# A change to a kernel

A Trainium2 kernel in Tile. Each change is traced through the code before it is run; then its result is given, and at the end why.

## The inputs

From the reference program:

~~~python
kernel_name = 'mk_cond_resid_d4_seqx_r2_8e0f27'
~~~

The reference program's inputs, by name, type and shape:

~~~text
x: float32 [4, 1024, 512]
cond_1024: float32 [4, 512]
L0_cond_Wx: float32 [512, 512]
L0_cond_Wh: float32 [512, 512]
L0_cond_b: float32 [512]
L1_cond_conv_b: float32 [512]
L1_cond_Wp: float32 [512, 128]
L1_cond_bp: float32 [128]
L1_cond_Ws: float32 [512, 64]
L1_cond_bs: float32 [64]
L1_cond_A_log: float32 [64]
L1_cond_dt_log: float32 [64]
L1_cond_Wo: float32 [64, 512]
L1_cond_bo: float32 [512]
L2_cond_Wx: float32 [512, 2048]
L2_cond_Wh: float32 [512, 2048]
L2_cond_b: float32 [2048]
L3_cond_base_layer: float32 [512, 512]
L3_cond_w1: float32 [512, 512]
L3_cond_b1: float32 [512]
L3_cond_w2: float32 [512, 8192]
L3_cond_b2: float32 [8192]
L3_cond_ln_g: float32 [512]
L3_cond_ln_b: float32 [512]
~~~

## The kernel

This version passes the check below.

~~~python
from contextlib import ExitStack
import concourse.bass as bass
import concourse.tile as tile
from concourse import mybir
from concourse._compat import with_exitstack
from concourse.masks import make_identity
F32 = mybir.dt.float32
BF16 = mybir.dt.bfloat16
AF = mybir.ActivationFunctionType
ALU = mybir.AluOpType
PSUM = bass.MemoryType.PSUM
P = 128
B, T, D = 4, 1024, 512
KC = D // P
TC = 32
NCHUNK = T // TC
TOK = TC * B
CT = 32
TAPS = B
NG = 4 * KC
NS = 64
RANK = 8
WR = 2
W2_BUFS = 4
NP = 3
EPS = 1e-5
XBUFS = 3
UNROLL = 12
LOOPED = 25
SERIES = [1.0 / (2 * n + 1) for n in range(1, 8)]
@with_exitstack
def cond_resid_kernel(ctx: ExitStack, tc: tile.TileContext, a: dict, out: bass.AP):
    nc = tc.nc
    ctx.enter_context(tc.manual_schedule())
    const = ctx.enter_context(tc.tile_pool(name="const", bufs=1))
    state = ctx.enter_context(tc.tile_pool(name="state", bufs=1))
    work = ctx.enter_context(tc.tile_pool(name="work", bufs=1))
    small = ctx.enter_context(tc.tile_pool(name="small", bufs=2))
    psum = ctx.enter_context(tc.tile_pool(name="psum", bufs=1, space=PSUM))
    def load(pool, name, shape, src, eng):
        t = pool.tile(shape, F32, name=name, tag=name)
        eng.dma_start(out=t, in_=src)
        return t
    def quads(eng, dst, src):
        for j in range(4):
            eng.dma_start(out=dst[CT * j : CT * (j + 1)], in_=src[j])
    def load_rows(pool, name, src, n, eng):
        t = pool.tile([P, KC, n], F32, name=name, tag=name)
        quads(eng, t, src.rearrange("(j c q) n -> j q c n", j=4, c=KC))
        return t
    def load_vec(pool, name, src, m, eng):
        t = pool.tile([P, m, KC], F32, name=name, tag=name)
        quads(eng, t, src)
        return t
    xin = [state.tile([P, KC, TC, B], F32, name=f"xin{i}", tag=f"xin{i}") for i in range(XBUFS)]
    xw0 = [state.tile([P, KC, TC, B], F32, name=f"xw0{i}", tag=f"xw0{i}") for i in range(2)]
    h0 = [state.tile([P, KC, TC, B], F32, name=f"h0{i}", tag=f"h0{i}") for i in range(2)]
    x2 = [state.tile([P, KC, TC, B], F32, name=f"x2{i}", tag=f"x2{i}") for i in range(2)]
    xw2 = [state.tile([P, 4, KC, TC, B], F32, name=f"xw2{i}", tag=f"xw2{i}") for i in range(2)]
    h2 = [state.tile([P, KC, TC, NP, B], F32, name=f"h2{i}", tag=f"h2{i}") for i in range(2)]
    def turns(n, name, shape):
        return [state.tile(shape, F32, name=f"{name}{i}", tag=f"{name}{i}") for i in range(n)]
    tt2 = [turns(2, f"tt2{m}", [P, 4, 2, B + CT]) for m in range(2)]
    gc = [turns(4, f"gc{m}", [P, 5, 2, B]) for m in range(2)]
    prod = [turns(2, f"prod{m}", [P, 2, 2, B]) for m in range(2)]
    th2 = [turns(4, f"th2{m}", [P, 2, B]) for m in range(2)]
    tt0 = turns(1, "tt0", [P, KC, CT])
    pre0 = turns(2, "pre0", [P, KC, B])
    x1 = state.tile([P, KC, 3 + TC, B], F32, name="x1", tag="x1")
    s1 = state.tile([NS, B], F32, name="s1", tag="s1")
    def load_x(c, src):
        quads(nc.sync, xin[c % XBUFS].rearrange("p c t b -> p c (t b)"),
              src.rearrange("(c q) (j n) -> j q c n", c=KC, j=4))
    columns = lambda name: a[name].rearrange("(c q) j -> j q c", c=KC).unsqueeze(2)
    b0 = load_vec(const, "b0", a["b0"].rearrange("j (c q) -> j q c", q=CT).unsqueeze(2), 1, nc.scalar)
    condT = const.tile([P, KC, B], F32, name="condT", tag="condT")
    quads(nc.scalar, condT, a["condT"].rearrange("(c q) j b -> j q c b", c=KC))
    load_x(0, a["xT"][0])
    wx0 = load_rows(const, "wx0", a["Wx0"], D, nc.sync)
    wh0 = load_rows(const, "wh0", a["Wh0"], D, nc.scalar)
    prep_ctx = ExitStack()
    prep = prep_ctx.enter_context(tc.tile_pool(name="prep", bufs=1))
    vec = load(const, "vec", [P, 4], a["vec"], nc.gpsimd)
    ln_g = load_vec(prep, "ln_g", columns("ln_gT"), 1, nc.gpsimd)
    ln_b = load_vec(prep, "ln_b", columns("ln_bT"), 1, nc.gpsimd)
    bm1 = load(prep, "bm1", [P, KC], a["bm1T"], nc.gpsimd)
    bm2 = load(prep, "bm2", [P, 2, KC, RANK], a["bm2T"], nc.gpsimd)
    conv_b = load_vec(const, "conv_b", columns("conv_bT"), 1, nc.gpsimd)
    bo = load_vec(const, "bo", a["bo"].rearrange("j (c q) -> j q c", q=CT).unsqueeze(2), 1, nc.gpsimd)
    b2 = const.tile([P, 4, KC], F32, name="b2", tag="b2")
    for g in range(4):
        quads(nc.gpsimd, b2[:, g], a["b2"].rearrange("(g j) (c q) -> g j q c", g=4, q=CT)[g])
    load_x(1, a["xT"][1])
    load_x(2, a["xT"][2])
    layer = const.tile([P, B, KC, D], F32, name="layer", tag="layer")
    for c in (1, 0, 2, 3):
        quads(nc.sync, layer[:, c], a["Wh2"].rearrange("(j c q) (g n) -> j c q g n", j=4, c=KC, g=4)[:, c])
    wh2 = [const.tile([P, KC, 4 * D], BF16, name=f"wh2{i}", tag=f"wh2{i}") for i in range(NP)]
    wp = const.tile([P, TAPS, KC, 2 * NS], F32, name="wp", tag="wp")
    quads(nc.sync, wp[:, TAPS - 1], a["Wp"].rearrange("(j c q) n -> j q c n", j=4, c=KC))
    ws = load_rows(const, "ws", a["Ws"], NS, nc.sync)
    wo = load(const, "wo", [NS, D], a["Wo"], nc.sync)
    wx2 = load_rows(const, "wx2", a["Wx2"], 4 * D, nc.sync)
    w1 = layer[:, 1]
    base = layer[:, B - 1]
    w2 = {}
    def load_w2(j):
        n = j % W2_BUFS
        w = layer[:, 2 * (n // 2), 2 * (n % 2) : 2 * (n % 2) + 2].rearrange("p a n -> p (a n)")
        w2[j] = w.rearrange("p (r k n) -> p r k n", r=WR, k=KC)
        nc.sync.dma_start(out=w, in_=a["w2T"][j])
    NW2 = 2 * KC * RANK // WR
    def load_late():
        quads(nc.sync, w1, a["w1"].rearrange("(j c q) n -> j q c n", j=4, c=KC))
        for j in range(W2_BUFS):
            load_w2(j)
        quads(nc.sync, base, a["base"].rearrange("(j c q) n -> j q c n", j=4, c=KC))
    def upper(x):
        return x.bitcast(BF16)[..., 1::2]
    def split(h, n):
        nc.vector.tensor_tensor(h[:, :, n], h[:, :, n - 1], upper(h[:, :, n - 1]), ALU.subtract)
    ident = const.tile([P, P], F32, name="ident", tag="ident")
    make_identity(nc, ident)
    for h in h0:
        nc.vector.memset(h[:, :, TC - 1, :], 0.0)
    nc.vector.tensor_copy(h0[1][:, :, TC - 1, :], condT)
    nc.vector.tensor_scalar(h2[1][:, :, TC - 1, 0, :], condT, 2.0, None, ALU.mult)
    for n in range(1, NP):
        split(h2[1][:, :, TC - 1], n)
    for m in range(2):
        nc.vector.memset(gc[m][0][:, 4], 0.0)
    nc.vector.memset(x1[:, :, 0:3, :], 0.0)
    nc.vector.memset(s1, 0.0)
    acc0 = psum.tile([P, P], F32, name="acc0", tag="acc0")
    acc2 = [psum.tile([P, 2 * P], F32, name=f"acc2{i}", tag=f"acc2{i}") for i in range(2)]
    for t in (acc0, *acc2):
        nc.vector.memset(t, 0.0)
    def softplus_parts(dst, z, n, tag, cut=1):
        def tmp(what):
            return small.tile([NS, n], F32, name=f"{tag}{what}", tag=f"{tag}{what}", bufs=1)
        e, u, w, p = (tmp(x) for x in "euwp")
        v = nc.vector
        jobs = [
            lambda: v.scalar_tensor_tensor(e, z, -1.0, z, ALU.mult, ALU.min),
            lambda: nc.scalar.activation(e, e, AF.Exp),
            lambda: v.tensor_scalar(u, e, 2.0, None, ALU.add),
        ]
        for q in range(cut):
            cols = slice(q * n // cut, (q + 1) * n // cut)
            jobs.append(lambda cols=cols: v.reciprocal(u[:, cols], u[:, cols]))
        jobs += [
            lambda: v.tensor_mul(u, u, e),
            lambda: v.tensor_mul(w, u, u),
            lambda: v.tensor_scalar(p, w, 2.0 * SERIES[-1], None, ALU.mult),
        ]
        for s in SERIES[-2::-1]:
            jobs.append(lambda s=s: v.scalar_tensor_tensor(p, p, 2.0 * s, w, ALU.add, ALU.mult))
        jobs += [
            lambda: v.scalar_tensor_tensor(p, p, 2.0, u, ALU.add, ALU.mult),
            lambda: v.scalar_tensor_tensor(dst, z, 0.0, p, ALU.max, ALU.add),
        ]
        return jobs
    sp = const.tile([NS, 2], F32, name="sp", tag="sp")
    dt = sp[:, 1:2]
    dec1 = const.tile([NS, 1], F32, name="dec1", tag="dec1")
    decay = const.tile([NS, TC], F32, name="decay", tag="decay")
    def prepare_decay():
        for f in softplus_parts(sp, vec[:NS, 2:4], 2, "p"):
            f()
        nc.vector.tensor_mul(dec1, sp[:, 0:1], dt)
        nc.vector.tensor_scalar(dec1, dec1, -1.0, 1.0, ALU.mult, ALU.add)
        nc.vector.tensor_copy(decay, dec1.to_broadcast([NS, TC]))
    def fold_conv():
        whole = wp[:, TAPS - 1]
        ps = bank("pp", [P, 1])
        for k in range(KC):
            nc.tensor.matmul(ps, whole[:, k], conv_b[:, 0, k : k + 1], start=(k == 0), stop=(k == KC - 1))
        nc.vector.tensor_add(vec[:, 0:1], vec[:, 0:1], ps)
        for tap in range(TAPS):
            for k in range(KC):
                nc.gpsimd.tensor_scalar(wp[:, tap, k], whole[:, k], condT[:, k, tap : tap + 1], None, ALU.mult)
    b2s = const.tile([P, 4, KC], F32, name="b2s", tag="b2s")
    def scale_b2():
        nc.vector.tensor_scalar(b2s[:, 0:3], b2[:, 0:3], 0.5, None, ALU.mult)
        nc.vector.tensor_copy(b2s[:, 3], b2[:, 3])
    def split_wh2(k, g):
        w, scale, cols = layer[:, k, g], 0.5 if g == 3 else 0.25, slice(g * D, (g + 1) * D)
        part = [x[:, k, cols] for x in wh2]
        left = xw2[1][:, 2 + g % 2].rearrange("p c t b -> p (c t b)")
        def first():
            nc.scalar.activation(part[0], upper(w), AF.Copy, scale=scale)
            nc.vector.scalar_tensor_tensor(left, w, scale, part[0], ALU.mult, ALU.subtract)
        def second():
            nc.scalar.copy(part[1], upper(left))
            nc.vector.tensor_tensor(part[2], left, part[1], ALU.subtract)
        return first, second
    def bank(name, shape, tag="fill", bufs=2):
        return psum.tile(shape, F32, name=name, tag=tag, bufs=bufs)
    def project(dst, w, x, c0, bias, scale):
        ps = bank("proj", [P, TOK])
        def mm():
            for k in range(KC):
                nc.tensor.matmul(ps, w[:, k, c0 : c0 + P], x[:, k], start=(k == 0), stop=(k == KC - 1))
        def end():
            nc.scalar.activation(dst, ps, AF.Identity, bias=bias, scale=scale)
        return mm, end
    def project0(c, m):
        return project(
            xw0[c % 2][:, m].rearrange("p t b -> p (t b)"), wx0, xin[c % XBUFS], P * m, b0[:, 0, m : m + 1], 1.0
        )
    def project2(c, g, m):
        return project(
            xw2[c % 2][:, g, m].rearrange("p t b -> p (t b)"), wx2, x2[c % 2], g * D + P * m,
            b2s[:, g, m : m + 1], 1.0 if g == 3 else 0.5,
        )
    def rnn_mm(c, t):
        h = h0[c % 2] if t else h0[(c - 1) % 2]
        for k in range(KC):
            for j in range(4):
                nc.tensor.matmul(
                    acc0[CT * j : CT * j + B, :],
                    h[:, k, (t - 1) % TC, :], wh0[:, k, j * P : (j + 1) * P],
                    start=(k == 0), stop=(k == KC - 1),
                )
    def rnn_pre(c, t):
        tt, pre = tt0[0], pre0[t % 2]
        nc.vector.transpose(tt.rearrange("p c b -> p (c b)"), acc0)
        nc.vector.tensor_add(pre, xw0[c % 2][:, :, t, :], tt[:, :, :B])
    def rnn_h(c, t):
        nc.scalar.activation(h0[c % 2][:, :, t, :], pre0[t % 2], AF.Tanh)
    def lstm_mm(c, t, kh, mh, ks=(0, 1)):
        h = h2[c % 2] if t else h2[(c - 1) % 2]
        for k in (2 * kh + x for x in ks):
            parts = upper(h[:, k, (t - 1) % TC].rearrange("p s b -> p (s b)"))
            for n in range(NP):
                w = wh2[n][:, k].rearrange("p (g n) -> p g n", g=4)
                for j in range(4):
                    n0 = P * j + 2 * CT * mh
                    nc.tensor.matmul(
                        acc2[mh][CT * j : CT * j + NP * B, :], parts, w[:, :, n0 : n0 + 2 * CT],
                        start=(k == 0 and n == 0), stop=(k == KC - 1 and n == NP - 1),
                    )
    def lstm_input(c, t, m):
        nc.scalar.copy(tt2[m][t % 2][:, :, :, :B], xw2[c % 2][:, :, 2 * m : 2 * m + 2, t, :])
    class Half:
        def __init__(self, c, t, m):
            self.m, self.tt, self.gc, self.th = m, tt2[m][t % 2], gc[m][t % 4], th2[m][t % 4]
            self.prod, self.c = prod[m][t % 2], gc[m][(t + 1) % 4][:, 4]
            self.out = h2[c % 2][:, 2 * m : 2 * m + 2, t]
        def transpose(self):
            nc.vector.transpose(
                self.tt[:, :, :, B:].rearrange("p g c b -> p (g c) b"), acc2[self.m]
            )
        def sum(self):
            nc.vector.tensor_reduce(
                self.gc[:, :4].rearrange("p g c b -> p (g c) b"),
                self.tt[:, :, :, : (1 + NP) * B].rearrange("p g c (s b) -> p (g c) b s", b=B),
                axis=mybir.AxisListType.X, op=ALU.add,
            )
        def gates(self):
            nc.scalar.activation(self.gc[:, :4], self.gc[:, :4], AF.Tanh)
        def products(self):
            nc.vector.scalar_tensor_tensor(
                self.prod, self.gc[:, 0:2], 1.0, self.gc[:, 3:5], ALU.add, ALU.mult
            )
        def cell(self):
            nc.vector.scalar_tensor_tensor(
                self.c, self.prod[:, 1], 0.5, self.prod[:, 0], ALU.mult, ALU.add
            )
        def tanh(self):
            nc.scalar.activation(self.th, self.c, AF.Tanh, scale=0.5)
        def h(self):
            nc.vector.scalar_tensor_tensor(
                self.out[:, :, 0], self.gc[:, 2], 1.0, self.th, ALU.add, ALU.mult
            )
        def split(self, n):
            split(self.out, n)
    def ssm_jobs(c):
        x, h, po = xin[c % XBUFS], h0[c % 2], {}
        v, act = nc.vector, nc.scalar
        def sm(name):
            return small.tile([NS, TOK], F32, name=name, tag=name, bufs=1)
        jobs = [
            (m // 2, ("gap", "end")[m % 2], lambda m=m: v.tensor_add(x1[:, m, 3:, :], x[:, m], h[:, m]))
            for m in range(KC)
        ]
        pb = bank("pb", [P, 2, TOK], tag="pb", bufs=1)
        def taps(k):
            for tap in range(TAPS):
                nc.tensor.matmul(
                    pb[:, 0, :], wp[:, tap, k], x1[:, k, tap : tap + TC, :],
                    start=(tap == 0 and k == 0), stop=(tap == TAPS - 1 and k == KC - 1),
                )
        def skip():
            for k in range(KC):
                nc.tensor.matmul(
                    pb[:NS, 1, :], ws[:, k], x1[:, k, 3:, :], start=(k == 0), stop=(k == KC - 1)
                )
        cg, z, e, u, w, p = (sm(n) for n in ("cg", "z", "e", "u", "w", "p"))
        bt, vv, y = z, e, w
        v3, y3 = (t.rearrange("p (t b) -> p t b", b=B) for t in (vv, y))
        y_last = y3[:, TC - 1, :]
        jobs += [(1 + k, "pe", lambda k=k: taps(k)) for k in range(KC)]
        jobs.append((5, "pe", skip))
        def turn(n):
            cols = slice(n * TOK // 4, (n + 1) * TOK // 4)
            v.reciprocal(u[:, cols], u[:, cols])
        jobs += [
            (4, "end", lambda: act.activation(z, pb[:NS, 0, :], AF.Identity, bias=vec[:NS, 0:1])),
            (4, "end", lambda: act.activation(e, pb[:NS, 0, :], AF.Abs, bias=vec[:NS, 0:1])),
            (5, "end", lambda: act.activation(e, e, AF.Exp, scale=-1.0)),
            (5, "end", lambda: act.activation(u, e, AF.Copy, bias=2.0)),
            (6, "end", lambda: act.activation(cg, pb[NS:, 0, :], AF.Tanh, bias=vec[NS:, 0:1])),
            (7, "end", lambda: v.tensor_mul(u, u, e)),
            (7, "end", lambda: v.tensor_mul(w, u, u)),
            (7, "end", lambda: act.activation(p, w, AF.Copy, scale=2.0 * SERIES[-1])),
            (12, "end", lambda: act.copy(s1, y_last)),
        ]
        chain = [lambda q=q: v.scalar_tensor_tensor(p, p, 2.0 * q, w, ALU.add, ALU.mult) for q in SERIES[-2::-1]]
        chain += [
            lambda: v.scalar_tensor_tensor(p, p, 2.0, u, ALU.add, ALU.mult),
            lambda: v.scalar_tensor_tensor(bt, z, 0.0, p, ALU.max, ALU.add),
            lambda: v.scalar_tensor_tensor(vv, pb[:NS, 1, :], vec[:NS, 1:2], bt, ALU.add, ALU.mult),
        ]
        for b in range(B):
            chain.append(lambda b=b: v.tensor_tensor_scan(
                y3[:, :, b], decay, v3[:, :, b], s1[:, b : b + 1], ALU.mult, ALU.add
            ))
        chain += [
            lambda: v.scalar_tensor_tensor(y, y, dt, cg, ALU.mult, ALU.mult),
        ]
        place = lambda n: ("gap", "end", "end")[n % 3]
        jobs += [(6 + n // 3, place(n), lambda n=n: turn(n)) for n in range(4)]
        jobs += [(8 + n // 3, place(n), f) for n, f in enumerate(chain)]
        def out_mm():
            po[0] = bank("ssm_out", [P, KC, TOK], tag="po", bufs=1)
            for m in range(KC):
                nc.tensor.matmul(po[0][:, m, :], wo[:, P * m : P * (m + 1)], y, start=True, stop=True)
        def x2_end(m):
            v.scalar_tensor_tensor(
                x2[c % 2][:, m].rearrange("p t b -> p (t b)"), po[0][:, m, :], bo[:, 0, m : m + 1],
                x1[:, m, 3:, :].rearrange("p t b -> p (t b)"), ALU.add, ALU.add,
            )
        jobs += [
            (13, "pe", out_mm),
            *((13 + m // 2, "end", lambda m=m: x2_end(m)) for m in range(KC)),
            (14, "end", lambda: act.copy(x1[:, :, 0:3, :], x1[:, :, TC : TC + 3, :])),
        ]
        return jobs
    hid = prep.tile([P, KC, B], F32, name="hid", tag="hid")
    xab = xw2[1][:, 0:2].rearrange("p g c t b -> p (g c t b)").rearrange(
        "p (h b r) -> p h b r", b=B, r=32
    )
    nc.gpsimd.memset(xab, 0.0)
    xr = w1.rearrange("p k (a r n) -> p (k a) r n", a=2, n=P // 2).rearrange(
        "p (h d) r n -> p h d r n", h=2
    )
    raw = [work.tile([P, D], F32, name=f"raw{i}", tag=x) for i, x in enumerate(("x3", "x4"))]
    for r in raw:
        nc.gpsimd.memset(r, 0.0)
    def adapt_norm():
        nc.vector.tensor_copy(
            xab[:, :, :, :RANK],
            bm2.rearrange("p h k r -> p (h k) r").unsqueeze(2).to_broadcast([P, 2 * KC, B, RANK]),
        )
        ones = xw2[1][:, 2, 0].rearrange("p t b -> p (t b)")
        nc.vector.memset(ones, 1.0 / D)
        ps = bank("pp", [P, KC, B])
        for k in range(KC):
            nc.tensor.matmul(ps[:, 0, :], ones, condT[:, k, :], start=(k == 0), stop=(k == KC - 1))
        mean = prep.tile([P, B], F32, name="mean", tag="mean")
        nc.vector.tensor_copy(mean, ps[:, 0, :])
        xc = prep.tile([P, KC, B], F32, name="xc", tag="xc")
        nc.vector.tensor_tensor(
            xc, condT, mean.unsqueeze(1).to_broadcast([P, KC, B]), ALU.subtract
        )
        sq = prep.tile([P, KC, B], F32, name="sq", tag="sq")
        nc.vector.tensor_mul(sq, xc, xc)
        ps = bank("pp", [P, KC, B])
        for k in range(KC):
            nc.tensor.matmul(ps[:, 0, :], ones, sq[:, k, :], start=(k == 0), stop=(k == KC - 1))
        rstd = prep.tile([P, B], F32, name="rstd", tag="rstd")
        nc.vector.tensor_scalar(rstd, ps[:, 0, :], EPS, None, ALU.add)
        nc.scalar.activation(rstd, rstd, AF.Sqrt)
        nc.vector.reciprocal(rstd, rstd)
        ae = prep.tile([P, KC, B], F32, name="ae", tag="ae")
        nc.vector.tensor_mul(ae, xc, rstd.unsqueeze(1).to_broadcast([P, KC, B]))
        for k in range(KC):
            nc.vector.tensor_scalar(
                ae[:, k], ae[:, k], ln_g[:, 0, k : k + 1], ln_b[:, 0, k : k + 1], ALU.mult, ALU.add
            )
        return ae
    def adapt_hidden():
        ae = adapt_norm()
        ps = bank("pp", [P, P])
        nc.vector.memset(ps, 0.0)
        for k in range(KC):
            w = w1[:, k].rearrange("p (m j q) -> p j m q", j=4, q=CT)
            for j in range(4):
                nc.tensor.matmul(
                    ps[CT * j : CT * j + B, :], ae[:, k, :], w[:, j],
                    start=(k == 0), stop=(k == KC - 1),
                )
        tt = prep.tile([P, KC, CT], F32, name="tth", tag="tth")
        nc.vector.transpose(tt.rearrange("p c b -> p (c b)"), ps)
        nc.vector.tensor_add(hid, tt[:, :, :B], bm1.unsqueeze(2).to_broadcast([P, KC, B]))
        nc.scalar.activation(hid, hid, AF.Gelu)
    def adapt_w2(j):
        half, hd, rg = j // (KC * RANK // WR), j // (RANK // WR) % KC, j % (RANK // WR)
        ps = bank("pp", [P, P // 2])
        for k in range(KC):
            for t in range(4):
                n0 = P // 2 * (t % 2)
                nc.tensor.matmul(
                    ps[CT * t : CT * t + B, :], hid[:, k, :], w2[j][:, t // 2, k, n0 : n0 + P // 2],
                    start=(k == 0), stop=(k == KC - 1),
                )
        for t in range(4):
            nc.vector.tensor_copy(xr[CT * t : CT * t + B, half, hd, rg], ps[CT * t : CT * t + B, :])
        if j + W2_BUFS < NW2:
            load_w2(j + W2_BUFS)
    def adapt_gather(half):
        for t in range(4):
            for g in range(RANK // WR):
                nc.gpsimd.dma_start(
                    out=raw[half].rearrange("(b r) n -> b r n", r=32)[:, WR * g + t // 2].rearrange(
                        "b (d h n) -> b h d n", d=KC, h=2
                    )[:, t % 2],
                    in_=xr[CT * t : CT * t + B, half, :, g],
                )
    xt = [prep.tile([P, D], F32, name=f"xt{i}", tag=f"xt{i}") for i in range(2)]
    turned = [xt[0].rearrange("p (c j q) -> p j c q", j=4, q=CT), xt[1].rearrange("p (j c q) -> p j c q", j=4, q=CT)]
    plain = lambda x: x.rearrange("p (j c q) -> p j c q", j=4, q=CT)
    def adapt_bias(half):
        pt = bank("pt", [P, D])
        for k in range(KC):
            nc.tensor.transpose(
                pt[:, k * P : (k + 1) * P], xab[:, half * KC + k].rearrange("p b r -> p (b r)"), ident
            )
        nc.vector.tensor_copy(turned[half], plain(pt))
    def adapt_sum(half):
        nc.vector.tensor_add(turned[half], turned[half], plain(raw[half]))
    def adapt_layer(b, k):
        r = slice(32 * b, 32 * b + RANK)
        pl = bank("pl", [P, D])
        nc.tensor.matmul(pl, xt[0][r, k * P : (k + 1) * P], xt[1][r], start=True, stop=True)
        nc.vector.tensor_add(layer[:, b, k, :], base[:, k, :], pl)
    def base_identity():
        for c in range(KC):
            for j in range(4):
                n0 = P * j + CT * c
                q = slice(CT * j, CT * (j + 1))
                nc.vector.scalar_tensor_tensor(
                    base[q, c, n0 : n0 + CT], ident[q, q], 2.0, base[q, c, n0 : n0 + CT],
                    ALU.mult, ALU.add,
                )
    early = {(-2, 0): [scale_b2], (-2, 30): [fold_conv], (-1, 0): [adapt_hidden], (0, 0): [base_identity]}
    def at(c, t, f):
        early.setdefault((c, t), []).append(f)
    late = None
    for n in range(4 * KC):
        first, second = split_wh2((1, 0, 2, 3)[n // 4], n % 4)
        t = 4 + 3 * n // 2
        if late:
            at(-2, t, late)
        at(-2, t, first)
        late = second
    at(-2, 29, late)
    at(-2, 30, load_late)
    for j in range(NW2):
        half = j // (NW2 // 2)
        c, t = (-1, 2 * j + 1) if half == 0 else (0, j - NW2 // 2)
        at(c, t, lambda j=j: adapt_w2(j))
        if j % (NW2 // 2) == NW2 // 2 - 1:
            at(c, t, lambda half=half: adapt_gather(half))
    for half in range(2):
        at(-1, 2 + 2 * half, lambda half=half: adapt_bias(half))
        at(0, 19, lambda half=half: adapt_sum(half))
    for b in range(B):
        for k in range(KC):
            at(0, 20 + (b * KC + k) * 3 // 4, lambda b=b, k=k: adapt_layer(b, k))
    def adapt_jobs(c, dst):
        x3 = work.tile([P, KC, B, TC], F32, name="x3", tag="x3")
        ps = bank("ada", [P, D], tag="ada", bufs=1)
        def add(m):
            nc.vector.scalar_tensor_tensor(
                x3[:, m].rearrange("p b t -> p t b"), h2[c % 2][:, m, :, 0], 0.5, x2[c % 2][:, m],
                ALU.mult, ALU.add,
            )
        def mm(k):
            for b in range(B):
                nc.tensor.matmul(
                    ps[TC * b : TC * (b + 1), :], x3[:, k, b, :], layer[:, b, k, :],
                    start=(k == 0), stop=(k == KC - 1),
                )
        def end():
            x4 = work.tile([P, D], F32, name="x4", tag="x4")
            nc.scalar.copy(x4, ps)
            for b in range(B):
                nc.sync.dma_start(out=dst(b), in_=x4[TC * b : TC * (b + 1), :])
        jobs = [(2 + m, "end", lambda m=m: add(m)) for m in range(KC)]
        jobs += [(6 + k, "pe", lambda k=k: mm(k)) for k in range(KC)]
        return jobs + [(5 + KC, "end", end)]
    def do_pass(c, src=None, dst=None, lstm=True, rnn=True, ssm=True, last=False):
        jobs = []
        if dst is not None:
            jobs += adapt_jobs(c - 1, dst)
        if ssm:
            jobs += ssm_jobs(c + 1)
        if src is not None:
            jobs.append((2, "end", lambda: load_x(c + 4, src)))
        if rnn and c + 3 < NCHUNK:
            for m in range(KC):
                mm, end = project0(c + 3, m)
                jobs += [((0, 10, 11, 12)[m], "pe", mm), ((0, 10, 11, 12)[m], "end", end)]
        if ssm:
            for g in range(4):
                for m in range(KC):
                    mm, end = project2(c + 1, g, m)
                    jobs += [(15 + 4 * g + m, "pe", mm), (15 + 4 * g + m, "end", end)]
        def do(t, place):
            for slot, where, f in jobs:
                if (slot, where) == (t, place):
                    f()
        for t in range(TC):
            if lstm:
                A, Bh = Half(c, t, 0), Half(c, t, 1)
                lstm_mm(c, t, 0, 0)
                lstm_mm(c, t, 0, 1, (0,))
                lstm_mm(c, t, 1, 0)
                lstm_mm(c, t, 0, 1, (1,))
                lstm_mm(c, t, 1, 1)
            do(t, "pe")
            if rnn:
                rnn_mm(c + 2, t)
            if lstm:
                A.transpose()
                A.sum()
                Bh.transpose()
                A.gates()
                A.products()
                A.cell()
                Bh.sum()
                A.tanh()
                A.h()
                A.split(1)
                Bh.gates()
                Bh.products()
                A.split(2)
                Bh.cell()
            do(t, "gap")
            if lstm:
                if not (last and t == TC - 1):
                    for m in range(2):
                        lstm_input(c if t + 1 < TC else c + 1, (t + 1) % TC, m)
                Bh.tanh()
                Bh.h()
                Bh.split(1)
                Bh.split(2)
            if rnn:
                rnn_pre(c + 2, t)
                rnn_h(c + 2, t)
            for f in early.pop((c, t), ()) if dst is None else ():
                f()
            do(t, "end")
    for m in range(KC):
        mm, end = project0(0, m)
        mm()
        end()
    prepare_decay()
    do_pass(-2, lstm=False, ssm=False)
    do_pass(-1, src=a["xT"][3], lstm=False)
    for m in range(2):
        lstm_input(0, 0, m)
    do_pass(0, src=a["xT"][4])
    assert not early
    prep_ctx.close()
    def dst(c):
        return lambda b: out[b, bass.ds(c * TC, TC), :]
    with tc.For_i(1, LOOPED, UNROLL) as i:
        for u in range(UNROLL):
            do_pass(
                1 + u, src=a["xT"][bass.ds(i + (u + 4), 1)].rearrange("c p n -> (c p) n"),
                dst=dst(i + (u - 1)),
            )
    for c in range(LOOPED, NCHUNK):
        do_pass(
            c, src=a["xT"][c + 4] if c + 4 < NCHUNK else None, dst=dst(c - 1), rnn=c + 2 < NCHUNK,
            ssm=c + 1 < NCHUNK, last=c + 1 == NCHUNK,
        )
    for _, _, f in adapt_jobs(NCHUNK - 1, dst(NCHUNK - 1)):
        f()
def kernel(**inputs):
    import concourse.bacc as _bacc
    import numpy as _np
    from concourse.bass_utils import run_bass_kernel_spmd as _run
    src = {k: _np.asarray(v) for k, v in inputs.items()}
    def permuted(w):
        n = w.shape[0]
        return w.reshape(n, -1, 4, KC, CT).transpose(0, 1, 3, 2, 4).reshape(n, -1)
    def chunks(v):
        return v.reshape(KC, P).T
    x = src["x"].reshape(B, NCHUNK, TC, KC, P)
    w2 = src["L3_cond_w2"].reshape(KC, P, 2, KC, P, RANK // WR, WR)
    bm2 = src["L3_cond_b2"].reshape(2, KC, P, RANK)
    half = [src["L1_cond_bs"], src["L1_cond_A_log"], src["L1_cond_dt_log"]]
    vec = [src["L1_cond_bp"], *(_np.concatenate([x, _np.zeros_like(x)]) for x in half)]
    laid = {
        "xT": x.transpose(1, 4, 3, 2, 0).reshape(NCHUNK, P, KC * TOK),
        "condT": src["cond_1024"].reshape(B, KC, P).transpose(2, 1, 0),
        "Wx0": permuted(src["L0_cond_Wx"]),
        "Wh0": src["L0_cond_Wh"],
        "b0": src["L0_cond_b"].reshape(KC, P),
        "conv_bT": chunks(src["L1_cond_conv_b"]),
        "Wp": src["L1_cond_Wp"],
        "Ws": src["L1_cond_Ws"],
        "Wo": permuted(src["L1_cond_Wo"]),
        "vec": _np.stack(vec, axis=1),
        "bo": src["L1_cond_bo"].reshape(KC, P),
        "Wx2": permuted(src["L2_cond_Wx"]),
        "Wh2": src["L2_cond_Wh"],
        "b2": src["L2_cond_b"].reshape(NG, P),
        "base": src["L3_cond_base_layer"],
        "w1": src["L3_cond_w1"],
        "bm1T": chunks(src["L3_cond_b1"]),
        "w2T": w2.transpose(2, 3, 5, 1, 6, 0, 4).reshape(2 * KC * RANK // WR, P, WR * KC * P),
        "bm2T": bm2.transpose(2, 0, 1, 3),
        "ln_gT": chunks(src["L3_cond_ln_g"]),
        "ln_bT": chunks(src["L3_cond_ln_b"]),
    }
    nc = _bacc.Bacc("TRN2", target_bir_lowering=False, num_devices=1)
    arrays, args = {}, {}
    for name, v in laid.items():
        v = _np.ascontiguousarray(v)
        arrays[f"in_{name}_dram"] = v
        args[name] = nc.dram_tensor(
            f"in_{name}_dram", v.shape, mybir.dt.from_np(v.dtype), kind="ExternalInput"
        ).ap()
    out = nc.dram_tensor("out_0_dram", (B, T, D), F32, kind="ExternalOutput").ap()
    with tile.TileContext(nc) as tc:
        cond_resid_kernel(tc, args, out)
    r = _run(nc, [arrays], core_ids=[0])
    return r.results[0]["out_0_dram"]
~~~

## The check

Each version is built for the chip and then run in the instruction-level simulator with its race detector on. The run must end, and the outputs must be finite and agree with the reference within bounds. A version can fail by a data race, a semaphore race, a deadlock, NaN or inf, wrong values, a read of memory that it has not written, or a refusal by the build. The simulator fills memory that was never written with NaN and refuses most reads of bytes that still belong to an earlier tile. Tile gives a tile its slot at its first write; tiles of one tag take their slots in the order in which the code first writes them, while other ready work may be reordered; a deadlock over slots is found when the kernel is built. The race detector takes semaphore waits and drains, with what follows from them, as order. Queue order serves between TensorE's matmuls and transposes, except in the row-tile case below; on another engine it does not order a compute instruction's write after an earlier compute instruction's read, whatever the distance. It also counts as data races, when nothing orders them, two engines on one PSUM bank and 32-partition quadrant, reads included; two matmuls from different row tiles of one tiling mode into one bank and quadrant; and two Pool instructions in which different Q7 cores both read or both write the same 16 partitions, the cores being counted from each operand's start partition. A wait on an engine's compute instruction covers its earlier compute instructions. Most reads of SBUF or PSUM bytes last written under another tensor's name are refused, padding included.

## Change 1, to the kernel above

~~~diff
--- before.py
+++ after.py
@@ -15,6 +15,7 @@
 TC = 32
 NCHUNK = T // TC
 TOK = TC * B
+TG = 8
 CT = 32
 TAPS = B
 NG = 4 * KC
@@ -80,7 +81,10 @@
     wh0 = load_rows(const, "wh0", a["Wh0"], D, nc.scalar)
     prep_ctx = ExitStack()
     prep = prep_ctx.enter_context(tc.tile_pool(name="prep", bufs=1))
-    vec = load(const, "vec", [P, 4], a["vec"], nc.gpsimd)
+    vec = const.tile([P, 4], F32, name="vec", tag="vec")
+    nc.gpsimd.dma_start(out=vec[:NS, 0:1], in_=a["vec"][:, 0:1])
+    nc.gpsimd.dma_start(out=vec[NS:, 0:1], in_=a["vec"][:, 1:2])
+    nc.gpsimd.dma_start(out=vec[:NS, 1:4], in_=a["vec"][:, 2:5])
     ln_g = load_vec(prep, "ln_g", columns("ln_gT"), 1, nc.gpsimd)
     ln_b = load_vec(prep, "ln_b", columns("ln_bT"), 1, nc.gpsimd)
     bm1 = load(prep, "bm1", [P, KC], a["bm1T"], nc.gpsimd)
@@ -196,23 +200,35 @@
         return first, second
     def bank(name, shape, tag="fill", bufs=2):
         return psum.tile(shape, F32, name=name, tag=tag, bufs=bufs)
-    def project(dst, w, x, c0, bias, scale):
-        ps = bank("proj", [P, TOK])
+    def tiled(dst, columns, x, first=True, final=True, tiles=4):
+        for j in range(tiles):
+            nc.tensor.matmul(dst[CT * j : CT * (j + 1)], columns(j), x, start=first, stop=final)
+    def project0(c, m):
+        ps = bank("proj0", [P, TOK])
         def mm():
             for k in range(KC):
-                nc.tensor.matmul(ps, w[:, k, c0 : c0 + P], x[:, k], start=(k == 0), stop=(k == KC - 1))
+                tiled(
+                    ps, lambda j: wx0[:, k, P * j + CT * m : P * j + CT * (m + 1)], xin[c % XBUFS][:, k],
+                    k == 0, k == KC - 1,
+                )
         def end():
-            nc.scalar.activation(dst, ps, AF.Identity, bias=bias, scale=scale)
+            nc.scalar.activation(
+                xw0[c % 2][:, m].rearrange("p t b -> p (t b)"), ps, AF.Identity, bias=b0[:, 0, m : m + 1]
+            )
         return mm, end
-    def project0(c, m):
-        return project(
-            xw0[c % 2][:, m].rearrange("p t b -> p (t b)"), wx0, xin[c % XBUFS], P * m, b0[:, 0, m : m + 1], 1.0
+    def input_mm(c, n, k, ps):
+        tok = x2[c % 2][:, k, TG * n : TG * (n + 1), :].rearrange("p t b -> p (t b)")
+        w = wx2[:, k].rearrange("p (g j n) -> p j g n", g=4, j=4)
+        for j in range(4):
+            nc.tensor.matmul(ps[CT * j : CT * (j + 1), :], tok, w[:, j], start=(k == 0), stop=(k == KC - 1))
+    def input_turn(c, n, g, ps):
+        nc.vector.transpose(
+            xw2[c % 2][:, g : g + 2, :, TG * n : TG * (n + 1), :].rearrange("p g c t b -> p (g c) (t b)"),
+            ps[:, g * P : (g + 2) * P],
         )
-    def project2(c, g, m):
-        return project(
-            xw2[c % 2][:, g, m].rearrange("p t b -> p (t b)"), wx2, x2[c % 2], g * D + P * m,
-            b2s[:, g, m : m + 1], 1.0 if g == 3 else 0.5,
-        )
+    def input_bias(c, n, g, m):
+        x = xw2[c % 2][:, g, m, TG * n : TG * (n + 2), :]
+        nc.scalar.activation(x, x, AF.Identity, bias=b2s[:, g, m : m + 1], scale=1.0 if g == 3 else 0.5)
     def rnn_mm(c, t):
         h = h0[c % 2] if t else h0[(c - 1) % 2]
         for k in range(KC):
@@ -287,14 +303,15 @@
         pb = bank("pb", [P, 2, TOK], tag="pb", bufs=1)
         def taps(k):
             for tap in range(TAPS):
-                nc.tensor.matmul(
-                    pb[:, 0, :], wp[:, tap, k], x1[:, k, tap : tap + TC, :],
-                    start=(tap == 0 and k == 0), stop=(tap == TAPS - 1 and k == KC - 1),
+                tiled(
+                    pb[:, 0, :], lambda j: wp[:, tap, k, CT * j : CT * (j + 1)], x1[:, k, tap : tap + TC, :],
+                    tap == 0 and k == 0, tap == TAPS - 1 and k == KC - 1,
                 )
         def skip():
             for k in range(KC):
-                nc.tensor.matmul(
-                    pb[:NS, 1, :], ws[:, k], x1[:, k, 3:, :], start=(k == 0), stop=(k == KC - 1)
+                tiled(
+                    pb[:, 1, :], lambda j: ws[:, k, CT * j : CT * (j + 1)], x1[:, k, 3:, :],
+                    k == 0, k == KC - 1, tiles=NS // CT,
                 )
         cg, z, e, u, w, p = (sm(n) for n in ("cg", "z", "e", "u", "w", "p"))
         bt, vv, y = z, e, w
@@ -335,7 +352,7 @@
         def out_mm():
             po[0] = bank("ssm_out", [P, KC, TOK], tag="po", bufs=1)
             for m in range(KC):
-                nc.tensor.matmul(po[0][:, m, :], wo[:, P * m : P * (m + 1)], y, start=True, stop=True)
+                tiled(po[0][:, m, :], lambda j: wo[:, P * j + CT * m : P * j + CT * (m + 1)], y)
         def x2_end(m):
             v.scalar_tensor_tensor(
                 x2[c % 2][:, m].rearrange("p t b -> p (t b)"), po[0][:, m, :], bo[:, 0, m : m + 1],
@@ -501,7 +518,26 @@
         jobs = [(2 + m, "end", lambda m=m: add(m)) for m in range(KC)]
         jobs += [(6 + k, "pe", lambda k=k: mm(k)) for k in range(KC)]
         return jobs + [(5 + KC, "end", end)]
-    def do_pass(c, src=None, dst=None, lstm=True, rnn=True, ssm=True, last=False):
+    def input_jobs(c):
+        jobs = []
+        for n in range(TC // TG):
+            ps = bank("proj2", [P, D], tag=("po", "ada")[n % 2], bufs=1)
+            t = 15 + KC * n
+            jobs += [(t + k, "pe", lambda n=n, k=k, ps=ps: input_mm(c, n, k, ps)) for k in range(KC)]
+            jobs += [
+                (t + KC - 1 + g // 2, "end", lambda n=n, g=g, ps=ps: input_turn(c, n, g, ps)) for g in (0, 2)
+            ]
+        jobs += [
+            (23 + (KC * g + m) // 2, "end", lambda g=g, m=m: input_bias(c, 0, g, m))
+            for g in range(4) for m in range(KC)
+        ]
+        return jobs
+    def late_jobs(c):
+        return [
+            ((KC * g + m) // 2, "end", lambda g=g, m=m: input_bias(c, 2, g, m))
+            for g in range(4) for m in range(KC)
+        ]
+    def do_pass(c, src=None, dst=None, lstm=True, rnn=True, ssm=True, late=True, last=False):
         jobs = []
         if dst is not None:
             jobs += adapt_jobs(c - 1, dst)
@@ -514,10 +550,9 @@
                 mm, end = project0(c + 3, m)
                 jobs += [((0, 10, 11, 12)[m], "pe", mm), ((0, 10, 11, 12)[m], "end", end)]
         if ssm:
-            for g in range(4):
-                for m in range(KC):
-                    mm, end = project2(c + 1, g, m)
-                    jobs += [(15 + 4 * g + m, "pe", mm), (15 + 4 * g + m, "end", end)]
+            jobs += input_jobs(c + 1)
+        if late:
+            jobs += late_jobs(c)
         def do(t, place):
             for slot, where, f in jobs:
                 if (slot, where) == (t, place):
@@ -568,8 +603,8 @@
         mm()
         end()
     prepare_decay()
-    do_pass(-2, lstm=False, ssm=False)
-    do_pass(-1, src=a["xT"][3], lstm=False)
+    do_pass(-2, lstm=False, ssm=False, late=False)
+    do_pass(-1, src=a["xT"][3], lstm=False, late=False)
     for m in range(2):
         lstm_input(0, 0, m)
     do_pass(0, src=a["xT"][4])
@@ -595,29 +630,28 @@
     import numpy as _np
     from concourse.bass_utils import run_bass_kernel_spmd as _run
     src = {k: _np.asarray(v) for k, v in inputs.items()}
-    def permuted(w):
-        n = w.shape[0]
-        return w.reshape(n, -1, 4, KC, CT).transpose(0, 1, 3, 2, 4).reshape(n, -1)
     def chunks(v):
         return v.reshape(KC, P).T
     x = src["x"].reshape(B, NCHUNK, TC, KC, P)
     w2 = src["L3_cond_w2"].reshape(KC, P, 2, KC, P, RANK // WR, WR)
     bm2 = src["L3_cond_b2"].reshape(2, KC, P, RANK)
-    half = [src["L1_cond_bs"], src["L1_cond_A_log"], src["L1_cond_dt_log"]]
-    vec = [src["L1_cond_bp"], *(_np.concatenate([x, _np.zeros_like(x)]) for x in half)]
+    vec = [
+        src["L1_cond_bp"][:NS], src["L1_cond_bp"][NS:], src["L1_cond_bs"],
+        src["L1_cond_A_log"], src["L1_cond_dt_log"],
+    ]
     laid = {
         "xT": x.transpose(1, 4, 3, 2, 0).reshape(NCHUNK, P, KC * TOK),
         "condT": src["cond_1024"].reshape(B, KC, P).transpose(2, 1, 0),
-        "Wx0": permuted(src["L0_cond_Wx"]),
+        "Wx0": src["L0_cond_Wx"],
         "Wh0": src["L0_cond_Wh"],
         "b0": src["L0_cond_b"].reshape(KC, P),
         "conv_bT": chunks(src["L1_cond_conv_b"]),
         "Wp": src["L1_cond_Wp"],
         "Ws": src["L1_cond_Ws"],
-        "Wo": permuted(src["L1_cond_Wo"]),
+        "Wo": src["L1_cond_Wo"],
         "vec": _np.stack(vec, axis=1),
         "bo": src["L1_cond_bo"].reshape(KC, P),
-        "Wx2": permuted(src["L2_cond_Wx"]),
+        "Wx2": src["L2_cond_Wx"],
         "Wh2": src["L2_cond_Wh"],
         "b2": src["L2_cond_b"].reshape(NG, P),
         "base": src["L3_cond_base_layer"],
~~~

### Trace

1. Hunks in order.
 - `TG = 8` is added.
 - `vec` becomes three gpsimd DMAs from a `[64, 5]` array.
 - `project`/`project2` go. `tiled`, `project0` (tag "fill"), `input_mm`, `input_turn` and `input_bias` arrive, touching `xw2`.
 - `taps`, `skip` and `out_mm` use 32-column matmuls into `pb` and `po`.
 - `input_jobs` takes PSUM tags "po" and "ada"; `late_jobs` runs in the next pass; `do_pass` gains `late`.
 - Passes -2 and -1 set `late=False`.
 - On the host, `permuted` is gone, so Wx0, Wo and Wx2 stay in natural column order, and `vec` is five 64-vectors.

2. `vec`. Column 0 rows 0-63 get bp[:64] and rows 64-127 get bp[64:]; `vec[:NS, 1:4]` gets bs, A_log, dt_log. `vec[NS:, 1:4]` is now never written. Who reads it? `prepare_decay` reads `vec[:NS, 2:4]`, `fold_conv` reads `vec[:, 0:1]`, the activations use `vec[:NS, 0:1]` and `vec[NS:, 0:1]`, and the chain uses `vec[:NS, 1:2]`. None touches rows 64-127 of columns 1-3. Shapes match: [64,1], [64,1], [64,3].

3. Column order for Wx0. The old permutation put original column j*128+c*32+q at c*128+j*32+q, so output partition 32j+q of block m held column 128j+32m+q. The new slice `wx0[:, k, P * j + CT * m : P * j + CT * (m + 1)]` goes to partitions 32j..32j+31 and gives the same columns. `wo` uses the same formula. For `wp` and `ws` the columns were natural already, and `CT * j` into partitions `CT * j` is the identity. With `tiles=NS // CT` = 2, `skip` writes partitions 0-63 of `pb[:, 1]`, the rows that `vv` reads.

4. Accumulation bits. The Trainium skill, on PSUM, states that a first matmul clears bits over the bank in the quadrants that it writes. In `tiled`, the four j outputs lie in four quadrants, each with its own start at k==0, so interleaving by j is harmless. Does `skip`, starting at slot 5 in the same bank as `taps`, break the taps sums? The taps chain ends with k=3 at slot 4, and only bits are cleared, not data; the slot-6 `cg` read finds its data. In `out_mm` each matmul of `tiled` is a single start/stop matmul at K=64, so later starts clear finished groups' bits only.

5. Legality of the matmuls. Stationary [128,32] or [64,32], moving up to 512 columns, output start partitions 0/32/64/96: the output start names the column tile. K is 128 or 64 and always starts at row 0, so no two different row tiles meet in one bank. For `input_mm`, `w[:, j]` is [P,4,128] = 512 columns into [32,512], 2 KiB, exactly one bank; `lstm_mm` has the same operand form with [P,4,64].

6. Values of the LSTM projection. Token block n holds t=8n..8n+7 times b=4, which is 32 tokens, the stationary columns. `ps` partition 32j+tok, column g*128+c*32+q holds original column g*512+j*128+c*32+q. `input_turn` transposes 32x32 blocks of `ps[:, g * P : (g + 2) * P]`: block (g,c) goes to partition 32j+q, free index tok. The output `[P, 8, 32]` has strides 128 and 1. (g c) merges since 512 = 4*128, and (t b) merges since t steps by 4. Tok order t*4+b matches. `Half.transpose` has the same 2-D in, 3-D strided out form.

7. Bias. Formerly the output was scale*ps + b2s; now `x` in place gets scale*x + b2s, with 0.5 for g<3 and 1.0 for g=3. Is each element biased exactly once? `input_bias(c, 0, …)` covers t 0-15 and `input_bias(c, 2, …)` covers 16-31, for 16 (g,m) pairs each. Yes, once.

8. Timetable.
 - n=0: mm slots 15-18, turns 18 (g 0,1) and 19 (g 2,3).
 - n=1: 19-22, turns 22, 23.
 - n=2: 23-26, turns 26, 27.
 - n=3: 27-30, turns 30, 31.
 - Early biases run 23..30. g=0,m=0 at 23 needs n=1's g=0 turn at 22. g=1 is at 25-26. g=2 first at 27 needs the turn at 23. All are traced later than their writers.
 - Late biases run in slots 0..7 of the following pass, after slot 31's turn.

 No job lies past slot 31, so none is dropped.

9. Consumers. `lstm_input` at slot t reads step t+1. Step 0 of chunk c+1 is read at slot 31 of pass c, after the slot-30 bias. Step 16 is read at slot 15, after late bias slot 7. For chunk 0, pass -1 runs `input_jobs(0)`; `lstm_input(0, 0, m)` follows; pass 0 with default `late=True` biases 16-31. For the last chunk, pass 30 runs input jobs and pass 31 has `ssm=False` but late on. Loop passes 1..12 keep parity because 12 is even; pass 13 of the second trip uses buffer 1 as u=0 does.

10. Does scratch in `xw2[1]` collide? `left` is used in pass -2 through slot 29, `xab` and `ones` in pass -1 until slot 4. Pass -1 writes `xw2[0]`; `xw2[1]` is first rewritten in pass 0 slot 18. `late=False` in pass -1 keeps late biases off that scratch.

11. `x2` lifetime. `x2_end` writes at slots 13 and 14, and `input_mm` reads from 15 to 30. `adapt_jobs(c-1)` reads the same parity at slots 2-5, before slot 13. In pass c+1, the writes hit the other parity.

12. PSUM slots. Banks: acc0 1, acc2 2, fill 2, pb 1, po 1, ada 1 = 8, unchanged. Could the shared tags deadlock? First writes on "po" per pass: `ssm_out` 13 (last read 14), proj2 n=0 at 15 (last read 19), n=2 at 23 (last read 27). On "ada": adapt `ps` slots 6-9, read at 9; n=1 at 19 (last read 23); n=3 at 27 (last read 31); next pass at 6. The proj2 `tile()` calls precede the `ssm_out` call, but slots go by first write, and every predecessor's last reader precedes the successor's first write. All three shapes are 512 fp32, and proj2 is fully written (4 quadrants, 512 columns) before its turn, so no stale or NaN bytes are read.

13. Bank conflicts. PE writing ada (n=1, slot 19) while DVE reads po (g=2 turn) means different banks. Within one tile the dependencies between PE writes and DVE reads are tracked, and reuse waits for release. Removing `project2` only thins the "fill" rotation.

14. DVE and ACT neighbours: the in-place ACT bias reads what DVE wrote, and `lstm_input` reads what ACT wrote. Both go through named state tiles, so Tile supplies the waits, as it does for `gc` in `gates`.

15. Weighing. No fault found. The riskiest new access is the in-place bias on `xw2` split across two passes; it is closed by the slot arithmetic `23 + (KC * g + m) // 2` and by `late=False` in the first two passes. A smaller residue is the 64-row by 32-column tile in `out_mm`. The forecast is a pass.

Verdict before the run: it passes the check (chance of passing: 86 in 100).

### Result

The version passed the check. It also gave the right result on a Trainium2 chip.

## Why change 1 passed

A near version deadlocked:

~~~text
DeadlockException: Deadlock detected!
Tile pp_2011 (needed by I-2012, InstMatmult from kernel.py::431) is waiting for a slot of tag 'fill' of pool 'psum' (bufs=2); all of that tag's slots are held by proj2_1149, proj2_1150.
If the tiles on a line above must be live at the same time, raise bufs= for their tag or give some of them another tag.
  line 674, in kernel: with tile.TileContext(nc) as tc:
~~~

From that version to this one:

~~~diff
--- before.py
+++ after.py
@@ -522,5 +522,5 @@
         jobs = []
         for n in range(TC // TG):
-            ps = bank("proj2", [P, D])
+            ps = bank("proj2", [P, D], tag=("po", "ada")[n % 2], bufs=1)
             t = 15 + KC * n
             jobs += [(t + k, "pe", lambda n=n, k=k, ps=ps: input_mm(c, n, k, ps)) for k in range(KC)]
~~~

The place most easily broken is the PSUM slots of the four `proj2` tiles. Each lives from its first matmul in slot `15 + KC * n` to the `input_turn` of g=2 four slots later, at "end". The next tile's first matmul is in that same slot, at "pe", so two must be live together.

`tag=("po", "ada")[n % 2], bufs=1` puts neighbours in different banks. In "po", `ssm_out` is read last in slot 14, n=0 runs 15 to 19, n=2 23 to 27. In "ada", the adapt tile ends in slot 9, n=1 runs 19 to 23, n=3 27 to 31. No tile needs its tag while an earlier one lives.

The near version used the default "fill", two slots shared with `pp`, `pt`, `pl` and `proj0`. The message shows both held by `proj2` tiles while a `pp` tile waits; its line, counted from the hunk header, is the matmul in `adapt_w2`. The rule, from the message, is that a tag cannot hold more live tiles than its bufs. Which n and j met, and in what build order, is not shown; likely pass -1. By the code, pass 0 would also want a third slot: in slot 23 `adapt_layer` takes a `pl` between n=2's first matmul and n=1's last turn (not run).

The trace in hindsight. The forecast was right. Step 12 decided it: it set out first write against last read for each tile of "po" and "ada", and those spans recount correctly. It did not ask why "fill" could not have served, which is the risk that the near version met. The pass settles the doubts left in step 15: the in-place bias split over two passes, and the 64-row by 32-column matmuls of `out_mm`. The chip's right result covers the same points, and the bank conflicts weighed in step 13.

To carry over. When a change lengthens a PSUM tile's life over several time slots, list first write and last read of every tile on its tag, one-off prologue tiles included, and count those live between a new tile's first matmul and its predecessor's last read against bufs.
